# Graph convolution with attention mixing and top-two expert feed-forward on nodes

A Trainium2 kernel in Tile, and a series of changes to it. Each change is traced through the code, then its result is given.

Phase 1 normalises the 12500 node rows into `xnt`, builds degrees and `dinv`, and fills the four `zt` arrays in DRAM with zeros. Phase 2 walks 391 groups of up to four edge tiles: PE builds messages from one-hot products, and Pool adds them into `zt` by indirect accumulating DMAs, while a weighted `fill` list interleaves the attention sums and the weight preparation. Phase 3 sums the four `zt` parts per 256-row unit, adds the self-loop term, runs the node layers, routes every node to two experts, and sends the rows to `slots`. `pair_steps` then runs each expert tile as split float32r matmuls with high and low halves. Tile draws the waits from the order of the code, save where phase 3 changes them by hand, as with `apart` and `after`; phase 3 also names SP and PE in a manual schedule.

## The inputs

The reference program's inputs, by name, type and shape:

~~~text
x: float32 [12500, 256]
src: int32 [200000]
dst: int32 [200000]
edge_weight: float32 [200000]
L0_gnn_W: float32 [256, 256]
L0_gnn_b: float32 [256]
L0_gnn_W1: float32 [256, 256]
L0_gnn_b1: float32 [256]
L0_gnn_W2: float32 [256, 256]
L0_gnn_b2: float32 [256]
L0_mix_w_qkv: float32 [256, 768]
L0_mix_b_qkv: float32 [768]
L0_mix_kln_g: float32 [32]
L0_mix_kln_b: float32 [32]
L0_mix_vln_g: float32 [32]
L0_mix_vln_b: float32 [32]
L0_mix_w1: float32 [256, 256]
L0_mix_b1: float32 [256]
L0_mix_w2: float32 [256, 256]
L0_mix_b2: float32 [256]
L0_ffn_gamma: float32 [256]
L0_ffn_beta: float32 [256]
L0_ffn_Wr: float32 [256, 8]
L0_ffn_br: float32 [8]
L0_ffn_W1: float32 [8, 256, 512]
L0_ffn_b1: float32 [8, 512]
L0_ffn_W2: float32 [8, 512, 256]
L0_ffn_b2: float32 [8, 256]
~~~

## The kernel

This version passes the check below. Parts that the changes do not touch are left out, as marked.

~~~python
import numpy as np
import concourse.bass as bass
import concourse.tile as tile
from concourse import mybir
F32 = mybir.dt.float32
I32 = mybir.dt.int32
BF = mybir.dt.bfloat16
FR = mybir.dt.float32r
AF = mybir.ActivationFunctionType
OP = mybir.AluOpType
AX = mybir.AxisListType
N = 12500
D = 256
E = 200000
NB = 98
NP = NB * 128
NR = NP + 256
LAST = N - (NB - 1) * 128
T = 1563
TP = E - (T - 1) * 128
GT = 4
NG = (T + GT - 1) // GT
NZ = 4
EPS = 1e-5
HEADS, HC = 8, 32
NE = 8
H = 512
CAP = NP + 256
NS = NE * CAP
PW = D + 1 + NE
BB = 7
NBB = NB // BB
BW = D + NE
PRE = 2
LA = 4
STAGES = (4, 6, 8, 10, 12, NBB)
KS = [(2 * a * BB * 128 - NE * 255) // 256 for a in STAGES[:-1]] + [(2 * N + NE * 255) // 256]
ND = 3
NX = 3
WAIT = 9
SK = 2
W2AT = 5
RATE = 1.5
LN_ = 8
DR, DA = 112, 16
LF = 1.1
OB = 5
LQ = 4
DQ = 5
LAG = 7
def nodes(b):
    return LAST if b == NB - 1 else 128
def build(tc, nc, d):
    from contextlib import ExitStack
    PSUM, DRAM = bass.MemoryType.PSUM, bass.MemoryType.DRAM
    ve, ac, gp, pe, sp = nc.vector, nc.scalar, nc.gpsimd, nc.tensor, nc.sync
    out = d['out']
    es = ExitStack()
    with es:
        es.enter_context(tc.manual_schedule(engines={mybir.EngineType.SP}))
        cst = es.enter_context(tc.tile_pool(name="cst", bufs=1))
        dr = es.enter_context(tc.tile_pool(name="dr", bufs=1, space=DRAM))
        xnt = dr.tile([NR, D], F32, name="xnt")
        dvt = dr.tile([NR, 1], F32, name="dvt")
        clt = dr.tile([T, 128], I32, name="clt")
        rwt = dr.tile([T, 128], F32, name="rwt")
        zt = [dr.tile([NR, D], F32, name=f"zt{k}") for k in range(NZ)]
        bst = dr.tile([NP, BW], F32, name="bst")
        xTt = dr.tile([128, 2, NP], F32, name="xTt")
        w1t = dr.tile([NE * 128, 2 * H + 4], F32, name="w1t")
        slots = dr.tile([NS + 256, PW], F32, name="slots")
        b2t = dr.tile([3, NE * D], BF, name="b2t")
        def ct(shape, name, dt=F32):
            return cst.tile(shape, dt, name=name)
        e12 = ExitStack()
        c12 = e12.enter_context(tc.tile_pool(name="c12", bufs=1))
        low = c12.tile([128, 128], F32, name="low")
        bdm = c12.tile([128, 128], F32, name="bdm")
        hd4 = c12.tile([128, 4], F32, name="hd4")
        sums = c12.tile([128, 2, 2], F32, name="sums")
        zer = c12.tile([128, D], F32, name="zer")
# ... lines 82 to 90 left out
        with tc.tile_pool(name="ini", bufs=1) as ini:
            ti = ini.tile([128, 128], I32, name="ti")
            gp.iota(ti, pattern=[[1, 128]], base=0, channel_multiplier=0)
            ve.tensor_copy(iot, ti)
            pi = ini.tile([128, 1], I32, name="pi")
            gp.iota(pi, pattern=[[0, 1]], base=0, channel_multiplier=1)
            ve.tensor_copy(pid, pi)
            hf = ini.tile([128, 128], F32, name="hf")
            hp = ini.tile([128, 1], F32, name="hp")
# ... lines 100 to 117 left out
        onf = c12.tile([128, 128], F32, name="onf")
# ... lines 119 to 131 left out
        with e12:
            edg = e12.enter_context(tc.tile_pool(name="edg", bufs=1))
            ed = edg.tile([128, 3, T], F32, name="ed")
            rel = edg.tile([128, T], F32, name="rel")
            bsi = edg.tile([1, NG], I32, name="bsi")
            fl = edg.tile([1, 1], I32, name="fl")
# ... lines 138 to 142 left out
def rsqrt(nc, pool, out, a, shape):
    ve = nc.vector
    r = pool.tile(shape, F32, name="rsq_r")
    q = pool.tile(shape, F32, name="rsq_q")
    nc.scalar.activation(out=r, in_=a, func=AF.Sqrt)
    ve.reciprocal(r, r)
    ve.tensor_tensor(out=q, in0=r, in1=r, op=OP.mult)
    ve.tensor_tensor(out=q, in0=q, in1=a, op=OP.mult)
    ve.tensor_scalar(out=q, in0=q, scalar1=-0.5, scalar2=1.5, op0=OP.mult, op1=OP.add)
    ve.tensor_tensor(out=out, in0=r, in1=q, op=OP.mult)
def rsqrt_bits(nc, pool, out, a, shape):
    ve = nc.vector
    y = pool.tile(shape, F32, name="rsb_y")
    h = pool.tile(shape, F32, name="rsb_h")
    q = pool.tile(shape, F32, name="rsb_q")
# ... lines 158 to 165 left out
def outside(ve, pool, rel):
    of = pool.tile([128, T], F32, name="of", bufs=1)
    o2 = pool.tile([128, T], F32, name="o2", bufs=1)
    ve.tensor_single_scalar(of, rel, 0.0, op=OP.is_lt)
    ve.tensor_single_scalar(o2, rel, 128.0, op=OP.is_ge)
    ve.tensor_tensor(out=of, in0=of, in1=o2, op=OP.add)
    ve.memset(of[TP:, T - 1:T], 0.0)
    return of
class V:
    def __init__(self, m):
        self.__dict__.update(m)
def phase1(m):
# ... lines 178 to 185 left out
    with tc.tile_pool(name="p1c", bufs=1) as pc, tc.tile_pool(name="p1", bufs=3) as p1, \
            tc.tile_pool(name="p1s", bufs=3) as p1s, tc.tile_pool(name="p1x", bufs=3) as p1x, \
            tc.tile_pool(name="ldp", bufs=2, space=v.PSUM) as ldp, \
            tc.tile_pool(name="p1p", bufs=2, space=v.PSUM) as pp, tc.tile_pool(name="p1d", bufs=1, space=v.PSUM) as pd, late:
        ld = early.enter_context(tc.tile_pool(name="ld", bufs=1))
        full = rest - 1
        e0, e1 = nf * 128 * 128, (T - 1) * 128
        a = ld.tile([128, 3, nf + 1, 128], F32, name="a")
        ai = ld.tile([128, 2, nf + 1, 128], I32, name="ai")
        def edge_load(k):
            t = a[:, 2] if k == 2 else ai[:, k]
            s = d[("src", "dst", "edge_weight")[k]]
            sp.dma_start(t[:, :nf], s[0:e0].rearrange("(c t p) -> t c p", t=128, p=128))
            sp.dma_start(t[:full, nf], s[e0:e1].rearrange("(t p) -> t p", p=128))
            sp.dma_start(t[full:rest, nf, 0:TP], s[e1:E].rearrange("(t p) -> t p", p=TP))
        def edge_turn(k):
            if k < 2:
                ve.tensor_copy(a[:, k], ai[:, k])
            for c0 in range(0, nf + 1, 4):
                pt = ldp.tile([128, 4, 128], F32, name="pt")
                w = 0
                for c in range(c0, min(c0 + 4, nf + 1)):
                    n = 128 if c < nf else rest
                    pe.transpose(pt[:, c - c0, :n], a[:n, k, c], v.idn[:n, :n])
                    w += n
                ac.activation(out=ed[:, k, c0 * 128:c0 * 128 + w], in_=pt.rearrange("p c e -> p (c e)")[:, :w], func=AF.Copy)
# ... lines 212 to 219 left out
        lo = pc.tile([128, T], F32, name="lo")
        da = pc.tile([128, T], BF, name="da")
        db = pc.tile([128, T], BF, name="db")
# ... lines 223 to 232 left out
        ka = pc.tile([128, DA, nq], BF, name="ka")
        ve.tensor_copy(ka, v.iot[:, :DA, None].to_broadcast([128, DA, nq]))
        deg = pd.tile([DR, DR], F32, name="deg")
        def edge_columns():
            edge_turn(1)
        def edge_tables():
            sp.dma_start(v.clt[0:nf * 128].rearrange("(c t) p -> t c p", t=128), ai[:, 1, :nf])
            sp.dma_start(v.clt[nf * 128:], ai[:rest, 1, nf])
            sp.dma_start(v.rwt[0:nf * 128].rearrange("(c t) p -> t c p", t=128), a[:, 0, :nf])
            sp.dma_start(v.rwt[nf * 128:], a[:rest, 0, nf])
        def windows():
            fr = p1s.tile([128, 128], F32, name="fr", bufs=1)
            ve.tensor_scalar(out=fr, in0=v.iot, scalar1=0.0, scalar2=v.pid, op0=OP.mult, op1=OP.add)
            ve.tensor_single_scalar(fr, fr, 0.0, op=OP.is_equal)
            pb = ldp.tile([128, NG], F32, name="pb", bufs=1)
            pe.matmul(pb, fr, ed[:, 1, 0:T:GT], start=True, stop=True)
            bs = p1s.tile([128, NG], F32, name="bs", bufs=1)
# ... lines 250 to 252 left out
            ve.tensor_tensor(out=rel[:, :ng * GT].rearrange("p (g j) -> p g j", j=GT),
                             in0=ed[:, 1, :ng * GT].rearrange("p (g j) -> p g j", j=GT),
                             in1=bs[:, :ng, None].to_broadcast([128, ng, GT]), op=OP.subtract)
            if ng < NG:
                ve.tensor_scalar(out=rel[:, ng * GT:], in0=ed[:, 1, ng * GT:], scalar1=bs[:, ng:], scalar2=None,
                                 op0=OP.subtract)
            ve.tensor_scalar(out=ed[:, 1], in0=ed[:, 0], scalar1=-1.0, scalar2=v.spare, op0=OP.mult, op1=OP.add)
        def strays():
            of = outside(ve, late.pool, rel)
            mx = p1s.tile([128, 1], F32, name="mx", bufs=1)
            ve.tensor_reduce(out=mx, in_=of, axis=AX.X, op=OP.max)
            pm = ldp.tile([128, NG], F32, name="pb", bufs=1)[:, 0:1]
            pe.matmul(pm, v.onf, mx, start=True, stop=True)
            ve.tensor_copy(v.fl, pm[0:1])
        def zeros(i):
            zb = v.zer[:, None, :]
            rows = slice(i * BB * 128, (i + 1) * BB * 128)
            for t in v.zt:
                sp.dma_start(t[rows].rearrange("(k p) f -> p k f", p=128), zb.to_broadcast([128, BB, D]))
            if i == NBB - 1:
                for t in [v.xnt, v.out] + v.zt:
                    sp.dma_start(t[NP:].rearrange("(k p) f -> p k f", p=128), zb.to_broadcast([128, 2, D]))
                sp.dma_start(v.dvt[NP:].rearrange("(k p) o -> p (k o)", p=128), v.zer[:, 0:2])
        def change():
            early.close()
            late.pool = late.enter_context(tc.tile_pool(name="p1y", bufs=2))
        st = {}
        def ln_load(i):
            x = p1x.tile([128, BB, D], F32, name="x")
            if i == NBB - 1:
                ve.memset(x[:, BB - 1], 0.0)
                sp.dma_start(x[:, :BB - 1], d['x'][i * BB * 128:(NB - 1) * 128].rearrange("(b p) f -> p b f", p=128))
                sp.dma_start(x[:LAST, BB - 1], d['x'][(NB - 1) * 128:N])
            else:
                sp.dma_start(x, d['x'][i * BB * 128:(i + 1) * BB * 128].rearrange("(b p) f -> p b f", p=128))
            st[i] = dict(x=x)
            zeros(i)
        def ln_sum(i):
            s = st[i]
            s['sm'] = p1s.tile([128, BB], F32, name="sm")
            s['nm'] = p1s.tile([128, BB], F32, name="nm")
            s['sq'] = p1s.tile([128, BB], F32, name="sq")
            s['nb'] = p1s.tile([128, BB], F32, name="nb")
            for j in range(BB):
                jk = p1s.tile([128, D], F32, name="jk")
                ac.activation(out=jk, in_=s['x'][:, j], func=AF.Identity, accum_out=s['sm'][:, j:j + 1])
            ve.tensor_single_scalar(s['nm'], s['sm'], -1.0 / D, op=OP.mult)
            ve.tensor_single_scalar(v.mu[:, i * BB:(i + 1) * BB], s['sm'], 1.0 / D, op=OP.mult)
        def ln_sq(i):
            s = st[i]
            for j in range(BB):
                jk = p1s.tile([128, D], F32, name="jk")
                ac.activation(out=jk, in_=s['x'][:, j], func=AF.Square, bias=s['nm'][:, j:j + 1],
                              accum_out=s['sq'][:, j:j + 1])
            r = v.rs[:, i * BB:(i + 1) * BB]
            ve.tensor_scalar(out=s['sq'], in0=s['sq'], scalar1=1.0 / D, scalar2=EPS, op0=OP.mult, op1=OP.add)
            rsqrt(nc, p1s, r, s['sq'], [128, BB])
            ve.tensor_tensor(out=s['nb'], in0=s['nm'], in1=r, op=OP.mult)
        def ln_out(i):
# ... lines 312 to 317 left out
            xT = late.pool.tile([128, 2, BB * 128], F32, name="xT")
            for j in range(BB):
                pt = pp.tile([128, 2, 128], F32, name="pt")
# ... lines 321 to 335 left out
        for q in range(nd):
            t0 = q * LN_
            n = min(LN_, T - t0)
            if q % LQ == 0:
                n4 = min(nq, T - t0)
                oa = p1.tile([128, DA, nq], BF, name="oa", bufs=2)
                ob = p1.tile([128, 7, nq], BF, name="ob", bufs=2)
                wb = p1.tile([128, nq, 7], F32, name="wb", bufs=2)
# ... lines 344 to 349 left out
            ol = p1.tile([128, LN_, DR], F32, name="ol", bufs=OB)
            ow = p1.tile([128, LN_, DA, 7], F32, name="ow", bufs=OB)
# ... lines 352 to 367 left out
        dg = pc.tile([DR, DR], F32, name="dg")
        mk = pc.tile([DR, DR], F32, name="mk")
# ... lines 370 to 374 left out
        pt = pp.tile([128, 2, 128], F32, name="pt")
        pe.transpose(pt[:DR, 0, :DR], dg, v.idn[:DR, :DR])
        dT = pc.tile([DR, DR], F32, name="dT")
# ... lines 378 to 381 left out
        db_ = pc.tile([NB, 128], F32, name="db_")
        sp.dma_start(db_, v.dvt[0:NP].rearrange("(b p) o -> b (p o)", p=128))
        pt = pp.tile([128, 2, 128], F32, name="pt")
        pe.transpose(pt[:, 0, :NB], db_, v.idn[:NB, :NB])
        ve.tensor_copy(v.dinv, pt[:, 0, :NB])
class Once:
    def __init__(self, pool):
        self.pool = pool
    def tile(self, shape, dt, name):
        n = int(np.prod(shape[1:]))
        tag = next(k for k in (8, 128, 512, 1028) if n <= k)
        return self.pool.tile(shape, dt, name=name, tag=f"o{tag}_{dt}", bufs={8: 12, 128: 4, 512: 4, 1028: 1}[tag])
class Prep:
    def __init__(self, m):
        self.__dict__.update(m)
    def col(self, t, src):
        self.ac.dma_start(t, src.rearrange("(c p) -> p c", p=128))
    def wide(self, t, src):
        self.ac.dma_start(t, src.rearrange("(c p) f -> p c f", p=128))
    def ps(self, shape):
        return self.wps.tile([128, 512], F32, name="w")[:shape[0], :shape[1]]
    def transposed(self, dst, src):
        for c in range(2):
            w = self.ps([128, 256])
            for q in range(2):
                self.pe.transpose(w[:, q * 128:(q + 1) * 128], src[:, q, c * 128:(c + 1) * 128], self.idn)
            self.ve.tensor_copy(dst[:, c], w)
    def split3(self, name, row, n, r3=None):
        if r3 is None:
            r3 = self.wt.tile([3, n], BF, name=name)
        r = row
        for k in range(3):
            p = self.rows.tile([1, n], BF, name="sp", tag="row", bufs=3)
            self.ve.tensor_copy(p, r)
            self.ac.dma_start(r3[k:k + 1], p)
            if k < 2:
                f = self.rows.tile([1, n], F32, name="sf", tag="row", bufs=3)
                self.ve.tensor_copy(f, p)
                r2 = self.rows.tile([1, n], F32, name="sr", tag="row", bufs=3)
                self.ve.tensor_tensor(out=r2, in0=r, in1=f, op=OP.subtract)
                r = r2
        return r3
    def centred(self, dst, src, p):
        for k in range(2):
            part = src[:, :, HC * (k + 1):HC * (k + 2)]
            s = self.tmp.tile([128, HEADS], F32, name="cs")
            self.ve.tensor_reduce(out=s[:p], in_=part, axis=AX.X, op=OP.add)
            self.ve.tensor_single_scalar(s[:p], s[:p], 1.0 / HC, op=OP.mult)
            self.ve.tensor_tensor(out=dst[:, k], in0=part, in1=s[:p, :, None].to_broadcast([p, HEADS, HC]),
                                  op=OP.subtract)
    def kv_weights(self):
        d, ve = self.d, self.ve
        self.wqkv = self.wt.tile([128, 2, 3 * D], F32, name="wqkv")
        self.wide(self.wqkv, d['L0_mix_w_qkv'])
        self.wkv = self.wt.tile([128, 2, 2 * D], F32, name="wkv")
        for c in range(2):
            self.centred(self.wkv[:, c].rearrange("p (k h x) -> p k h x", k=2, h=HEADS),
                         self.wqkv[:, c].rearrange("p (h x) -> p h x", h=HEADS), 128)
        br = self.rows.tile([1, 3 * D], F32, name="br")
        self.ac.dma_start(br, d['L0_mix_b_qkv'].rearrange("(o f) -> o f", o=1))
        bk = self.rows.tile([1, 2 * D], F32, name="bk")
        self.centred(bk.rearrange("p (k h x) -> p k h x", k=2, h=HEADS), br.rearrange("p (h x) -> p h x", h=HEADS), 1)
        self.bkv3 = self.split3("bkv3", bk, 2 * D)
        self.acc = self.aps.tile([128, 2, 136], F32, name="acc")
    def kv_block(self, b):
# ... lines 447 to 449 left out
        if j == 0:
            self.xk = self.tmp.tile([128, 2, BB * 128], F32, name="xk")
            ac.dma_start(self.xk, self.xTt[:, :, b * 128:(b + BB) * 128])
            self.kr = self.tmp.tile([128, BB, 2 * D], F32, name="kr", tag="t14")
            self.ks = self.tmp.tile([128, BB, 4, 4], F32, name="ks")
# ... lines 455 to 461 left out
        q = self.tmp.tile([128, 512], F32, name="q")
# ... lines 463 to 466 left out
    def kv_norm(self):
# ... lines 468 to 472 left out
        rr = self.tmp.tile([128, BB, 2, 4], F32, name="rr")
        ve.tensor_tensor(out=rr, in0=s[:, :, 0:2], in1=s[:, :, 2:4], op=OP.mult)
        kn = self.tmp.tile([128, BB, 2, 132], F32, name="kn", tag="t7")
# ... lines 476 to 481 left out
    def kv_sum(self, b, kr, kn, s):
        pe = self.pe
        n = nodes(b)
        j = b % BB
        for c in range(2):
            pe.matmul(self.acc[:, c, 0:132], kr[:n, j, D + c * 128:D + (c + 1) * 128], kn[:n, j, c],
                      start=(b == 0 and c == 0), stop=False, skip_group_check=True)
            pe.matmul(self.acc[:, c, 132:136], kr[:n, j, c * 128:(c + 1) * 128], s[:n, j, c], start=False,
                      stop=(b == NB - 1 and c == 1), skip_group_check=True)
    def kv_batch(self, i):
        if i:
            prev = self.kv_norm()
        for j in range(BB):
            if i:
                self.kv_sum((i - 1) * BB + j, *prev)
            if i < NBB:
                self.kv_block(i * BB + j)
            yield
    def mix_weights(self):
        d, ve, pe = self.d, self.ve, self.pe
        t = self.once
        A = t.tile([128, 2, 136], F32, name="A")
        ve.tensor_copy(A, self.acc)
        for c in range(2):
            for o in (128, 132):
                u4 = t.tile([128, 4], F32, name="u4")
                ve.scalar_tensor_tensor(out=u4, in0=A[:, c, o:o + 4], scalar=1.0, in1=self.hd4, op0=OP.mult, op1=OP.mult,
                                        accum_out=self.sums[:, c, o // 4 - 32:o // 4 - 31])
        g = self.wt.tile([128, 4, HC], F32, name="gk")
        h = self.wt.tile([128, 4, HC], F32, name="hk")
        self.ac.dma_start(g, d['L0_mix_kln_g'][None, None, :].to_broadcast([128, 4, HC]))
        self.ac.dma_start(h, d['L0_mix_kln_b'][None, None, :].to_broadcast([128, 4, HC]))
        gv = t.tile([128, 1], F32, name="gv")
        bv = t.tile([128, 1], F32, name="bv")
# ... lines 516 to 520 left out
        bq = t.tile([128, 2], F32, name="bq")
# ... lines 522 to 525 left out
        w1 = self.wt.tile([128, 2, D], F32, name="mw1")
        self.wide(w1, d['L0_mix_w1'])
        b1 = t.tile([128, 2], F32, name="mb1")
        self.col(b1, d['L0_mix_b1'])
        wq = t.tile([128, 2, D], F32, name="wq")
        wqT = t.tile([128, 2, D], F32, name="wqT")
# ... lines 532 to 535 left out
        P = t.tile([128, 2, D], F32, name="P")
        for c in range(2):
            sm = t.tile([128, 128], F32, name="sm")
# ... lines 539 to 541 left out
            G = t.tile([128, 128], F32, name="G")
            u = t.tile([128, 128], F32, name="u")
            sv = t.tile([128, 1], F32, name="sv")
# ... lines 545 to 554 left out
        self.M = self.wt.tile([128, 2, D], F32, name="M")
# ... lines 556 to 560 left out
        self.mc = self.wt.tile([128, 2], F32, name="mc")
# ... lines 562 to 566 left out
    def node_weights(self):
        d, ve, pe = self.d, self.ve, self.pe
        t = self.once
        self.gam = self.wt.tile([128, 2], F32, name="gam")
        self.bet = self.wt.tile([128, 2], F32, name="bet")
        self.col(self.gam, d['L0_ffn_gamma'])
        self.col(self.bet, d['L0_ffn_beta'])
        wr = t.tile([128, 2, NE], F32, name="wr")
        self.wide(wr, d['L0_ffn_Wr'])
        rb = t.tile([128, NE], F32, name="rb")
# ... lines 577 to 584 left out
        for c in range(2):
            bb = t.tile([128, 128], F32, name="bb")
# ... lines 587 to 589 left out
        wa = t.tile([128, 2, D], F32, name="wa")
        wb = t.tile([128, 2, D], F32, name="wb")
        waT = t.tile([128, 2, D], F32, name="waT")
# ... lines 593 to 600 left out
        b0 = t.tile([128, 2], F32, name="gb0")
        b1 = t.tile([128, 2], F32, name="gb1")
# ... lines 603 to 609 left out
        self.mw2 = self.wt.tile([128, 2, BW], F32, name="mw2")
        for dst, name in ((self.w2e, 'L0_gnn_W2'), (self.mw2, 'L0_mix_w2')):
            w2 = t.tile([128, 2, D], F32, name="w2")
            w2T = t.tile([128, 2, D], F32, name="w2T")
# ... lines 614 to 621 left out
        self.sc = self.wt.tile([128, 3, NB], F32, name="sc")
# ... lines 623 to 626 left out
        self.ms = self.wt.tile([128, NB, NE], F32, name="ms")
        ve.tensor_tensor(out=self.ms, in0=self.mu[:, :, None].to_broadcast([128, NB, NE]),
                         in1=self.sbc[:, None, :].to_broadcast([128, NB, NE]), op=OP.mult)
        rr = t.tile([1, BW], F32, name="rr")
        r2 = t.tile([1, D], F32, name="r2")
# ... lines 632 to 634 left out
        c0 = t.tile([128, 2], F32, name="c0")
        c1 = t.tile([128, 2], F32, name="c1")
# ... lines 637 to 644 left out
    def expert_weights(self, e):
        d, ve, pe = self.d, self.ve, self.pe
        t = self.once
        o = t.tile([128, 2 * H + 4], F32, name="eo")
        w1 = o[:, 0:2 * H].rearrange("p (c f) -> p c f", c=2)
        self.wide(w1, d['L0_ffn_W1'][e])
        b1 = t.tile([128, 4], F32, name="eb1")
        self.col(b1, d['L0_ffn_b1'][e])
        w = self.ps([128, 4])
        for j in range(4):
            for c in range(2):
                pe.matmul(w[:, j:j + 1], w1[:, c, j * 128:(j + 1) * 128], self.bet[:, c:c + 1], start=(c == 0), stop=(c == 1))
        ve.tensor_tensor(out=o[:, 2 * H:], in0=w, in1=b1, op=OP.add)
        for c in range(2):
            ve.tensor_scalar(out=w1[:, c], in0=w1[:, c], scalar1=self.gam[:, c:c + 1], scalar2=None, op0=OP.mult)
        self.ac.dma_start(self.w1t[e * 128:(e + 1) * 128], o)
        b2 = t.tile([1, D], F32, name="eb2")
        self.ac.dma_start(b2, d['L0_ffn_b2'][e][None, :])
        self.split3(None, b2, D, self.b2t[:, e * D:(e + 1) * D])
    def mix_load(self, k):
        n = min(512, NP - k * 512)
        t2 = self.tmp.tile([128, 2, 1024], F32, name="t2", tag="t14")
# ... lines 667 to 670 left out
        last = (k * 4 + nb == NB)
        nf = nb - 1 if last else nb
        r0 = k * 512
        if last:
# ... lines 675 to 679 left out
    def mix_hidden(self, k):
# ... lines 681 to 687 left out
        self.gT = self.tmp.tile([128, 2, 512], F32, name="gT", tag="t7")
# ... lines 689 to 694 left out
    def mix_block(self, b):
# ... lines 696 to 705 left out
        xr = t.tile([128, D], F32, name="xr", bufs=3)
        ac.activation(out=xr, in_=self.xb[:, j], func=AF.Identity, scale=sc[:, 0, b:b + 1], bias=sc[:, 1, b:b + 1])
        o = t.tile([128, BW], F32, name="o", bufs=5)
# ... lines 709 to 713 left out
class Edges:
    def __init__(self, m):
        self.__dict__.update(m)
        self.G = {}
        self.e3 = self.e12.enter_context(self.tc.tile_pool(name="e3", bufs=LA + 1))
        self.e2 = self.e12.enter_context(self.tc.tile_pool(name="e2", bufs=3))
    @staticmethod
    def tiles(g):
        return range(g * GT, min(T, g * GT + GT))
    def load(self, g, scales=True):
        s = self.G[g] = {}
        n = len(self.tiles(g)) * 128
        s['r'] = r = self.sp.value_load(self.bsi[0:1, g:g + 1], min_val=0, max_val=N - 1)
        s['rb'] = self.e3.tile([128, GT * 128], F32, name="rb")
        s['xw'] = self.e3.tile([128, D], F32, name="xw")
        self.sp.dma_start(s['rb'][:, :n], self.rwt[g * GT:g * GT + n // 128].rearrange("(o t) p -> o (t p)", o=1)
                          .to_broadcast([128, n]))
        self.sp.dma_start(s['xw'], self.xnt[bass.ds(r, 128), :])
        if scales:
            self.load_scales(g)
    def load_scales(self, g):
        s = self.G[g]
        s['dw'] = self.e3.tile([128, 1], F32, name="dw")
        self.sp.dma_start(s['dw'], self.dvt[bass.ds(s['r'], 128), :])
    def onehots(self, g):
        ve, e2 = self.ve, self.e2
        s = self.G[g]
        s['oh'] = e2.tile([128, GT, 128], F32, name="oh")
        s['sm'] = e2.tile([128, GT, 128], F32, name="sm")
        cnt = e2.tile([128, GT], F32, name="cnt")
# ... lines 744 to 752 left out
        tt = e2.tile([128, GT], F32, name="tt")
        ve.scalar_tensor_tensor(out=tt[:, :n], in0=cnt[:, :n], scalar=1.0, in1=self.ed[:, 1, sl], op0=OP.is_gt, op1=OP.mult)
        s['ix'] = self.e3.tile([128, GT], I32, name="ix", bufs=8)
        ve.tensor_tensor(out=s['ix'][:, :n], in0=tt[:, :n], in1=self.ed[:, 0, sl], op=OP.add)
    def expand(self, g):
        s = self.G[g]
        n = len(self.tiles(g))
        pb = self.bps.tile([128, GT, 128], F32, name="pb")
        for j in range(n):
            self.pe.matmul(pb[:, j], s['oh'][:, j], s['sm'][:, j], start=True, stop=True)
        s['b'] = self.e2.tile([128, GT, 128], F32, name="b")
        self.ac.activation(out=s['b'][:, :n], in_=pb[:, :n], func=AF.Copy, scale=s['dw'])
    def send(self, g):
        s = self.G.pop(g)
        n = len(self.tiles(g))
        ms = self.e2.tile([128, GT, D], F32, name="ms")
        for j0 in range(0, n, 2):
            k = min(2, n - j0)
            pm = self.mps.tile([128, 2, D], F32, name="pm")
            for j in range(k):
                self.pe.matmul(pm[:, j], s['b'][:, j0 + j], s['xw'], start=True, stop=True)
            self.ac.activation(out=ms[:, j0:j0 + k], in_=pm[:, :k], func=AF.Copy)
        for j, t in enumerate(self.tiles(g)):
            self.gp.indirect_dma_start(out=self.zt[t % NZ][:, :],
                                       out_offset=bass.IndirectOffsetOnAxis(ap=s['ix'][:, j:j + 1], axis=0),
                                       in_=ms[:, j], in_offset=None, compute_op=OP.add,
                                       bounds_check=NR - 1, oob_is_err=True)
def phase2(m):
    v = V(m)
    tc, eg = v.tc, v.eg
    with tc.tile_pool(name="wt", bufs=1) as wt, tc.tile_pool(name="mt", bufs=2) as tmp, tc.tile_pool(name="on", bufs=1) as on, \
            tc.tile_pool(name="bps", bufs=2, space=v.PSUM) as bps, tc.tile_pool(name="mps", bufs=2, space=v.PSUM) as mps, \
            tc.tile_pool(name="wps", bufs=3, space=v.PSUM) as wps, tc.tile_pool(name="aps", bufs=1, space=v.PSUM) as aps:
        pr = Prep(dict(m, wt=wt, tmp=tmp, once=Once(on), rows=on, wps=wps, aps=aps))
        eg.bps, eg.mps = bps, mps
        kv = [it for i in range(NBB + 1) for it in [pr.kv_batch(i)] * BB]
        kv = [(lambda it: next(it, None), (it,), 3) for it in kv]
        fill = [(pr.kv_weights, (), 1)]
        fill += kv[:BB * 2]
        fill.append((pr.node_weights, (), 3))
        kv = kv[BB * 2:]
        for e in range(NE):
            fill += kv[:BB + 3]
            kv = kv[BB + 3:]
            fill.append((pr.expert_weights, (e,), 1))
        fill += kv
        fill.append((pr.mix_weights, (), 3))
        for k in range((NB + 3) // 4):
            fill.append((pr.mix_hidden, (k,), 3))
            for b in range(k * 4, min(NB, k * 4 + 4)):
                fill.append((pr.mix_block, (b,), 1))
        total = sum(w for _, _, w in fill)
        at = pos = 0
        for g in range(NG + LA):
# ... lines 807 to 812 left out
            if 0 <= g - LA < NG:
                eg.send(g - LA)
            while pos < len(fill) and at * (NG + LA) < total * (g + 1):
                f, a, w = fill[pos]
                f(*a)
                at += w
                pos += 1
def stragglers(m):
# ... lines 821 to 823 left out
    with tc.tile_pool(name="sl", bufs=2) as sl, \
            tc.tile_pool(name="sps", bufs=2, space=v.PSUM) as sps:
        flag = nc.values_load(v.fl[0:1, 0:1], min_val=0, max_val=128)
        with tc.If(flag > 0):
            of = outside(ve, sl, v.rel)
            with tc.For_i(0, T, 1) as i:
                c3 = sl.tile([128, 3], F32, name="c3")
                ve.tensor_copy(c3, v.ed[:, :, bass.ds(i, 1)].rearrange("p k o -> p (k o)"))
                o1 = sl.tile([128, 1], F32, name="o1")
                ve.tensor_copy(o1, of[:, bass.ds(i, 1)])
                ci = sl.tile([128, 1], I32, name="ci")
                sp.dma_start(ci, v.clt[bass.ds(i, 1), :].rearrange("o p -> p o"))
                rb = sl.tile([128, 128], F32, name="rb1")
                sp.dma_start(rb, v.rwt[bass.ds(i, 1), :].to_broadcast([128, 128]))
                g = sl.tile([128, D], F32, name="g")
                dv = sl.tile([128, 1], F32, name="dv")
# ... lines 840 to 845 left out
                dm = sl.tile([128, 128], F32, name="dm")
                cn = sl.tile([128, 1], F32, name="cn")
# ... lines 848 to 850 left out
                tt = sl.tile([128, 1], F32, name="tt1")
                ve.scalar_tensor_tensor(out=tt, in0=cn, scalar=1.0, in1=c3[:, 1:2], op0=OP.is_gt, op1=OP.mult)
                ix = sl.tile([128, 1], I32, name="ix1")
                ve.tensor_tensor(out=ix, in0=tt, in1=c3[:, 0:1], op=OP.add)
                ps = sps.tile([128, D], F32, name="ps1")
                pe.matmul(ps, dm, g, start=True, stop=True)
                ms = sl.tile([128, D], F32, name="ms1")
# ... lines 858 to 860 left out
def phase3(m):
# ... lines 862 to 864 left out
    def stage(i):
        return next(p for p, n in enumerate(STAGES) if i < n)
    def apart(ins, *groups):
        for g in groups:
            tc.declare_no_dep(ins.ins, group=g, reason="other rows")
    def after(ins, done):
        for x in done:
            tc.add_manual_dep(ins.ins, x.name, mybir.DependencyInfo(mybir.DependencyClass.Sync, mybir.DependencyReason.DATA),
                              reason="rows of its stage")
# ... lines 874 to 876 left out
    with tc.tile_pool(name="r", bufs=1) as r, \
            tc.tile_pool(name="nl", bufs=ND) as nl, tc.tile_pool(name="nt", bufs=2) as nt, \
            tc.tile_pool(name="ns", bufs=2) as ns, tc.tile_pool(name="nq", bufs=1) as nq, \
            tc.tile_pool(name="fl", bufs=2) as fl, tc.tile_pool(name="ft", bufs=2) as ft, \
            tc.tile_pool(name="np1", bufs=1, space=v.PSUM) as np1, tc.tile_pool(name="np2", bufs=2, space=v.PSUM) as np2, \
            tc.tile_pool(name="fp1", bufs=1, space=v.PSUM) as fp1, \
            tc.manual_schedule(engines={mybir.EngineType.SP, mybir.EngineType.PE}):
        w2h = r.tile([128, NE, 4, D], FR, name="w2h")
        w2l = r.tile([128, NE, 4, D], FR, name="w2l")
        b23 = r.tile([3, NE * D], BF, name="b23")
        run = r.tile([128, NE], F32, name="run")
        rowb = r.tile([128, NE], F32, name="rowb")
        pw = r.tile([1, NE], I32, name="pw")
        def big(shape):
            w = fl.tile([128, 2 * H + 4], F32, name="w")[:, 0:int(np.prod(shape))]
            return w.rearrange("p (a b) -> p a b", b=shape[1])
        def pad_rows():
            p = fl.tile([128, 2, PW], F32, name="x")
            ve.memset(p, 0.0)
            for j in range(2):
                ve.tensor_single_scalar(p[:, j, D:D + 1], v.spare, float(j * 128), op=OP.add)
            return p
        def w2_load(e):
            w = big([4, D])
            sp.dma_start(w, d['L0_ffn_W2'][e].rearrange("(c p) f -> p c f", p=128))
            ve.tensor_copy(w2h[:, e], w)
            ve.tensor_tensor(out=w2l[:, e], in0=w, in1=w2h[:, e], op=OP.subtract)
        U, X = {}, {}
        def load(u):
            s = U[u] = {}
            rows = slice(u * 256, (u + 1) * 256)
            for k in range(NZ):
                s[k] = nl.tile([128, 2, D], F32, name=f"z{k}")
                sp.dma_start(s[k], v.zt[k][rows].rearrange("(b p) f -> p b f", p=128))
            s['xn'] = nl.tile([128, 2, D], F32, name="xn", bufs=NX)
            sp.dma_start(s['xn'], v.xnt[rows].rearrange("(b p) f -> p b f", p=128))
        def load_base(u):
            s = U[u]
            s['bs'] = nl.tile([128, 2, BW], F32, name="bs")
            sp.dma_start(s['bs'], v.bst[u * 256:(u + 1) * 256].rearrange("(b p) f -> p b f", p=128))
        def node_turn(u):
            s = U[u]
            z0, z1, z2, z3 = (s[k] for k in range(NZ))
            ve.tensor_tensor(out=z0, in0=z0, in1=z1, op=OP.add)
            ve.tensor_tensor(out=z2, in0=z2, in1=z3, op=OP.add)
            ve.tensor_tensor(out=z0, in0=z0, in1=z2, op=OP.add)
            for j in range(2):
                b = u * 2 + j
                ve.scalar_tensor_tensor(out=z0[:, j], in0=s['xn'][:, j], scalar=v.dinv[:, b:b + 1], in1=z0[:, j],
                                        op0=OP.mult, op1=OP.add)
                ac.activation(out=z0[:, j], in_=z0[:, j], func=AF.Copy, scale=v.dinv[:, b:b + 1])
            pz = np1.tile([128, 2, 2, 128], F32, name="pz")
            for j in range(2):
                for c in range(2):
                    pe.transpose(pz[:, c, j], z0[:, j, c * 128:(c + 1) * 128], v.idn)
            s['zT'] = nt.tile([128, 2, 256], F32, name="zT", bufs=1)
            ac.activation(out=s['zT'], in_=pz.rearrange("p c j n -> p c (j n)"), func=AF.Copy)
        def node_hidden(u):
            s = U[u]
            ph = np1.tile([128, 2, 256], F32, name="nh")
            s['hT'] = nt.tile([128, 2, 256], F32, name="hT", bufs=SK - 1)
            for o in range(2):
                for c in range(2):
                    pe.matmul(ph[:, o], v.wg[:, c, o * 128:(o + 1) * 128], s['zT'][:, c], start=(c == 0), stop=(c == 1))
            for o in range(2):
                ac.activation(out=s['hT'][:, o], in_=ph[:, o], func=AF.Relu, bias=v.bg[:, o:o + 1])
        def node_out(u, j):
            s = U[u]
            i, k = divmod(u * 2 + j, BB)
            if k == 0:
                X[i] = dict(xe=ns.tile([128, BB, PW], F32, name="xe", bufs=3), mv=ns.tile([128, BB, 2], F32, name="mv"))
            x = X[i]
            px = np2.tile([128, BW], F32, name="px")
# ... lines 950 to 952 left out
            st = nt.tile([128, 6], F32, name="st")
# ... lines 954 to 957 left out
        def t(name, w=BB):
            return nq.tile([128, w], F32, name=name)
        def t8(name):
            return nq.tile([128, BB, NE], F32, name=name)
        def bc(a):
            return a[:, :, None].to_broadcast([128, BB, NE])
        def b8(a):
            return a[:, None, :].to_broadcast([128, BB, NE])
# ... lines 966 to 984 left out
        def choose(i):
# ... lines 986 to 988 left out
            for k in range(2):
                mk, eq, ik = t(f"mk{k}"), t8(f"eq{k}"), t(f"ik{k}")
                ok = ns.tile([128, BB, NE], F32, name=f"ok{k}")
# ... lines 992 to 1002 left out
            se = s['se'] = ns.tile([128, BB, NE], BF, name="se")
# ... lines 1004 to 1026 left out
        def normed(i, j):
            s = X[i]
            ac.activation(out=s['xe'][:, j, 0:D], in_=s['xe'][:, j, 0:D], func=AF.Identity, scale=s['rr'][:, j:j + 1],
                          bias=s['nb'][:, j:j + 1])
        def places(i):
            s = X[i]
            se = s['se']
            pp = np2.tile([128, 2, BB, NE], F32, name="pp", tag="px")
# ... lines 1035 to 1045 left out
            for k in range(2):
# ... lines 1047 to 1049 left out
                qi = ns.tile([128, BB], I32, name=f"qi{k}")
                ve.tensor_copy(qi, qs)
                s['qi'].append(qi)
        def dispatch(i, j):
            s = X[i]
            n = nodes(i * BB + j)
            for k in range(2):
                ins = gp.indirect_dma_start(out=v.slots[:, :],
                                            out_offset=bass.IndirectOffsetOnAxis(ap=s['qi'][k][:n, j:j + 1], axis=0),
                                            in_=s['xe'][:n, j], in_offset=None, bounds_check=NS - 1, oob_is_err=True)
                p = stage(i)
                apart(ins, "sent", *[f"load{q}" for q in range(p)])
                tc.add_to_no_dep_group("sent", ins.ins)
                tc.add_to_no_dep_group(f"sent{p}", ins.ins)
                sent[p].append(ins.ins)
# ... lines 1065 to 1085 left out
        P = {}
        taken = r.tile([128, NE], F32, name="taken")
        def table(p):
# ... lines 1089 to 1091 left out
            def t(x, w, dt=F32):
                return nq.tile([128, w], dt, name=x)
            def b3(a):
                return a[:, :, None].to_broadcast([128, n, NE])
            def b8(a):
                return a[:, None, :].to_broadcast([128, n, NE])
            ti = r.tile([1, 3, n], I32, name=f"ti{p}")
            ei = r.tile([128, n], F32, name=f"ei{p}")
# ... lines 1100 to 1122 left out
            ex, g8, rw = nq.tile([128, n, NE], F32, name="ex"), nq.tile([128, n, NE], F32, name="g8"), t("rw", n)
# ... lines 1124 to 1142 left out
        def pads():
            p = pad_rows()
            for e in range(NE):
                q = sp.value_load(pw[0:1, e:e + 1], min_val=0, max_val=NS - 256)
                ins = sp.dma_start(v.slots[bass.ds(q, 256), :].rearrange("(k p) f -> p k f", p=128), p)
                apart(ins, "sent", "pads", *[f"load{q}" for q in range(ns_ - 1)])
                tc.add_to_no_dep_group("pads", ins.ins)
                sent[-1].append(ins.ins)
        def fload(i):
            s = P[i]
            k = s['k']
            if k == 0 and s['p'] == ns_ - 1:
                pads()
            q = sp.value_load(s['ti'][0:1, 0, k:k + 1], min_val=0, max_val=NS)
            s['x'] = fl.tile([128, 2, PW], F32, name="x")
            ins = sp.dma_start(s['x'], v.slots[bass.ds(q, 256), :].rearrange("(k p) f -> p k f", p=128))
            p = s['p']
            apart(ins, *[f"sent{q}" for q in range(p + 1, ns_)])
            tc.add_to_no_dep_group(f"load{p}", ins.ins)
            if k == 0:
                after(ins, sent[p])
            q = sp.value_load(s['ti'][0:1, 1, k:k + 1], min_val=0, max_val=(NE - 1) * 128)
            s['w'] = fl.tile([128, 2 * H + 4], F32, name="w")
            sp.dma_start(s['w'], v.w1t[bass.ds(q, 128), :])
        def split(i, half):
            s = P[i]
            w = s['w'][:, 0:2 * H].rearrange("p (c k f) -> p c k f", c=2, k=2)[:, :, half]
            wh = s[f'wh{half}'] = ft.tile([128, 2, H // 2], FR, name="wh", bufs=3)
            wl = s[f'wl{half}'] = ft.tile([128, 2, H // 2], FR, name="wl", bufs=3)
            ve.tensor_copy(wh, w)
            ve.tensor_tensor(out=wl, in0=w, in1=wh, op=OP.subtract)
            if not half:
                s['b1'] = ft.tile([128, 4], F32, name="b1", bufs=3)
                ve.tensor_copy(s['b1'], s['w'][:, 2 * H:])
        def turn(i):
            s = P[i]
            pz = fp1.tile([128, 2, 2, 128], F32, name="fz")
            for j in range(2):
                for c in range(2):
                    pe.transpose(pz[:, c, j], s['x'][:, j, c * 128:(c + 1) * 128], v.idn)
            pz = pz.rearrange("p c j n -> p c (j n)")
            s['xh'] = ft.tile([128, 2, 256], FR, name="xh")
            s['xl'] = ft.tile([128, 2, 256], FR, name="xl")
            ac.activation(out=s['xh'], in_=pz, func=AF.Copy)
            ve.tensor_tensor(out=s['xl'], in0=pz, in1=s['xh'], op=OP.subtract)
            s['g'] = ft.tile([128, 2], F32, name="g")
            s['ix'] = fl.tile([128, 2], I32, name="ix", bufs=8)
            for j in range(2):
                jk = ft.tile([128, NE], F32, name="jk")
                ve.scalar_tensor_tensor(out=jk, in0=v.io8, scalar=s['ei'][:, s['k']:s['k'] + 1], in1=s['x'][:, j, D + 1:],
                                        op0=OP.is_equal, op1=OP.mult, accum_out=s['g'][:, j:j + 1])
            ve.tensor_copy(s['ix'], s['x'][:, :, D])
        def hidden(i, half):
            s = P[i]
            ph = fp1.tile([128, 2, 256], F32, name=f"ph{half}")
            h = ft.tile([128, 2, 256], F32, name="h")
            hh = s[f'hh{half}'] = ft.tile([128, 2, 256], FR, name="hh", bufs=3)
            hl = s[f'hl{half}'] = ft.tile([128, 2, 256], FR, name="hl", bufs=3)
            wh, wl = s[f'wh{half}'], s[f'wl{half}']
            for o in range(2):
                n = 0
                for c in range(2):
                    for w, x in ((wh, s['xh']), (wh, s['xl']), (wl, s['xh'])):
                        pe.matmul(ph[:, o], w[:, c, o * 128:(o + 1) * 128], x[:, c], start=(n == 0), stop=(n == 5))
                        n += 1
            for o in range(2):
                b = half * 2 + o
                ac.activation(out=hh[:, o], in_=ph[:, o], func=AF.Gelu, bias=s['b1'][:, b:b + 1])
                ac.activation(out=h[:, o], in_=ph[:, o], func=AF.Gelu, bias=s['b1'][:, b:b + 1])
            ve.tensor_tensor(out=hl, in0=h, in1=hh, op=OP.subtract)
        def result(i):
            s = P.pop(i)
            q = pe.value_load(s['ti'][0:1, 2, s['k']:s['k'] + 1], min_val=0, max_val=NE - 1)
            py = fp1.tile([128, 2, D], F32, name="py")
            wh = w2h.rearrange("p e c f -> p (e c f)")
            wl = w2l.rearrange("p e c f -> p (e c f)")
            y = fl.tile([128, 2, D], F32, name="y", bufs=3)
# ... lines 1220 to 1243 left out
        def node_steps():
# ... lines 1245 to 1254 left out
            def advance():
                while routes:
                    i = next(routes[0], -1)
                    if i is None:
                        return None
                    routes.pop(0)
                    if i >= 0:
                        return i
            for u in range(nu + SK):
# ... lines 1264 to 1273 left out
                if u < nu:
                    node_turn(u)
                    if 0 < u and u + ND - 1 < nu:
                        load(u + ND - 1)
                if u + ND - SK < nu:
                    load_base(u + ND - SK)
                if W2AT <= u < W2AT + NE:
                    w2_load(u - W2AT)
# ... lines 1282 to 1286 left out
        def pair_steps():
# ... lines 1288 to 1290 left out
            split(0, 0)
            turn(0)
            yield
            for i in range(n + 1):
                if i < n:
                    split(i, 1)
# ... lines 1297 to 1305 left out
                if i + 1 < n:
                    split(i + 1, 0)
# ... lines 1308 to 1313 left out
        for i in node_steps():
            if i is not None and i >= 0 and i + 1 in STAGES:
                soon.append([WAIT, 3 * KS[stage(i)] - 5])
            if soon and soon[0][0] == 0:
                ready = soon.pop(0)[1]
# ... lines 1319 to 1327 left out
_INS = ['x', 'src', 'dst', 'edge_weight',
# ... lines 1329 to 1332 left out
def kernel(**inputs):
# ... lines 1334 to 1337 left out
    for name in _INS:
        a = np.ascontiguousarray(inputs[name])
        arrays[f"in_{name}"] = a
        d[name] = nc.dram_tensor(f"in_{name}", a.shape, mybir.dt.from_np(a.dtype), kind="ExternalInput").ap()
    d['out'] = nc.dram_tensor("out_0", (NR, D), F32, kind="ExternalOutput").ap()
# ... lines 1343 to 1347 left out
~~~

## The check

Each version is built for the chip and then run in the instruction-level simulator with its race detector on. The run must end, and the outputs must be finite and agree with the reference within bounds. A version can fail by a data race (a PSUM bank conflict among them), a semaphore race, a deadlock, NaN or inf, wrong values, a read of memory that it has not written, or a refusal by the build. The simulator fills memory that was never written with NaN and refuses most reads of bytes that still belong to an earlier tile. Tile gives a tile its slot at its first write; tiles of one tag take their slots in the order in which the code first writes them, while other ready work may be reordered; a deadlock over slots is found when the kernel is built.

## Change 1, to the kernel above

~~~diff
--- before.py
+++ after.py
@@ -37,6 +37,7 @@
 KS = [(2 * a * BB * 128 - NE * 255) // 256 for a in STAGES[:-1]] + [(2 * N + NE * 255) // 256]
 ND = 3
 NX = 3
+NW = 2
 WAIT = 9
 SK = 2
 W2AT = 5
@@ -67,7 +68,8 @@
         zt = [dr.tile([NR, D], F32, name=f"zt{k}") for k in range(NZ)]
         bst = dr.tile([NP, BW], F32, name="bst")
         xTt = dr.tile([128, 2, NP], F32, name="xTt")
-        w1t = dr.tile([NE * 128, 2 * H + 4], F32, name="w1t")
+        w1t = dr.tile([NE * 128, 4 * H], F32, name="w1t")
+        b1t = dr.tile([NE * 128, 4], F32, name="b1t")
         slots = dr.tile([NS + 256, PW], F32, name="slots")
         b2t = dr.tile([3, NE * D], BF, name="b2t")
         def ct(shape, name, dt=F32):
@@ -389,8 +391,8 @@
         self.pool = pool
     def tile(self, shape, dt, name):
         n = int(np.prod(shape[1:]))
-        tag = next(k for k in (8, 128, 512, 1028) if n <= k)
-        return self.pool.tile(shape, dt, name=name, tag=f"o{tag}_{dt}", bufs={8: 12, 128: 4, 512: 4, 1028: 1}[tag])
+        tag = next(k for k in (8, 128, 512, 1024) if n <= k)
+        return self.pool.tile(shape, dt, name=name, tag=f"o{tag}_{dt}", bufs={8: 12, 128: 4, 512: 4, 1024: 1}[tag])
 class Prep:
     def __init__(self, m):
         self.__dict__.update(m)
@@ -645,8 +647,7 @@
     def expert_weights(self, e):
         d, ve, pe = self.d, self.ve, self.pe
         t = self.once
-        o = t.tile([128, 2 * H + 4], F32, name="eo")
-        w1 = o[:, 0:2 * H].rearrange("p (c f) -> p c f", c=2)
+        w1 = t.tile([128, 2, H], F32, name="ew1")
         self.wide(w1, d['L0_ffn_W1'][e])
         b1 = t.tile([128, 4], F32, name="eb1")
         self.col(b1, d['L0_ffn_b1'][e])
@@ -654,10 +655,15 @@
         for j in range(4):
             for c in range(2):
                 pe.matmul(w[:, j:j + 1], w1[:, c, j * 128:(j + 1) * 128], self.bet[:, c:c + 1], start=(c == 0), stop=(c == 1))
-        ve.tensor_tensor(out=o[:, 2 * H:], in0=w, in1=b1, op=OP.add)
+        ve.tensor_tensor(out=b1, in0=w, in1=b1, op=OP.add)
+        self.ac.dma_start(self.b1t[e * 128:(e + 1) * 128], b1)
         for c in range(2):
             ve.tensor_scalar(out=w1[:, c], in0=w1[:, c], scalar1=self.gam[:, c:c + 1], scalar2=None, op0=OP.mult)
-        self.ac.dma_start(self.w1t[e * 128:(e + 1) * 128], o)
+        wh = t.tile([128, 2, H], FR, name="ewh")
+        ve.tensor_copy(wh, w1)
+        ve.tensor_tensor(out=w1, in0=w1, in1=wh, op=OP.subtract)
+        for k, x in enumerate((wh.bitcast(F32), w1)):
+            self.ac.dma_start(self.w1t[e * 128:(e + 1) * 128, k * 2 * H:(k + 1) * 2 * H], x.rearrange("p c f -> p (c f)"))
         b2 = t.tile([1, D], F32, name="eb2")
         self.ac.dma_start(b2, d['L0_ffn_b2'][e][None, :])
         self.split3(None, b2, D, self.b2t[:, e * D:(e + 1) * D])
@@ -888,8 +894,7 @@
         rowb = r.tile([128, NE], F32, name="rowb")
         pw = r.tile([1, NE], I32, name="pw")
         def big(shape):
-            w = fl.tile([128, 2 * H + 4], F32, name="w")[:, 0:int(np.prod(shape))]
-            return w.rearrange("p (a b) -> p a b", b=shape[1])
+            return fl.tile([128] + shape, F32, name="w2", bufs=1)
         def pad_rows():
             p = fl.tile([128, 2, PW], F32, name="x")
             ve.memset(p, 0.0)
@@ -1162,18 +1167,11 @@
             if k == 0:
                 after(ins, sent[p])
             q = sp.value_load(s['ti'][0:1, 1, k:k + 1], min_val=0, max_val=(NE - 1) * 128)
-            s['w'] = fl.tile([128, 2 * H + 4], F32, name="w")
-            sp.dma_start(s['w'], v.w1t[bass.ds(q, 128), :])
-        def split(i, half):
-            s = P[i]
-            w = s['w'][:, 0:2 * H].rearrange("p (c k f) -> p c k f", c=2, k=2)[:, :, half]
-            wh = s[f'wh{half}'] = ft.tile([128, 2, H // 2], FR, name="wh", bufs=3)
-            wl = s[f'wl{half}'] = ft.tile([128, 2, H // 2], FR, name="wl", bufs=3)
-            ve.tensor_copy(wh, w)
-            ve.tensor_tensor(out=wl, in0=w, in1=wh, op=OP.subtract)
-            if not half:
-                s['b1'] = ft.tile([128, 4], F32, name="b1", bufs=3)
-                ve.tensor_copy(s['b1'], s['w'][:, 2 * H:])
+            s['w'] = fl.tile([128, 2, 2, H], FR, name="w", bufs=NW)
+            qg = gp.value_load(s['ti'][0:1, 1, k:k + 1], min_val=0, max_val=(NE - 1) * 128)
+            gp.dma_start(s['w'].rearrange("p k c f -> p (k c f)"), v.w1t[bass.ds(qg, 128), :])
+            s['b1'] = fl.tile([128, 4], F32, name="b1", bufs=4)
+            sp.dma_start(s['b1'], v.b1t[bass.ds(q, 128), :])
         def turn(i):
             s = P[i]
             pz = fp1.tile([128, 2, 2, 128], F32, name="fz")
@@ -1198,7 +1196,7 @@
             h = ft.tile([128, 2, 256], F32, name="h")
             hh = s[f'hh{half}'] = ft.tile([128, 2, 256], FR, name="hh", bufs=3)
             hl = s[f'hl{half}'] = ft.tile([128, 2, 256], FR, name="hl", bufs=3)
-            wh, wl = s[f'wh{half}'], s[f'wl{half}']
+            wh, wl = (s['w'][:, k, :, half * 256:half * 256 + 256] for k in range(2))
             for o in range(2):
                 n = 0
                 for c in range(2):
@@ -1288,12 +1286,10 @@
             n = KS[-1]
             fload(0)
             fload(1)
-            split(0, 0)
             turn(0)
             yield
             for i in range(n + 1):
                 if i < n:
-                    split(i, 1)
                     hidden(i, 0)
                     yield
                 if i + 1 < n:
@@ -1303,8 +1299,6 @@
                     yield
                 if i + 2 < n:
                     fload(i + 2)
-                if i + 1 < n:
-                    split(i + 1, 0)
                 if i < n:
                     hidden(i, 1)
                     yield
~~~

The high/low split of the expert `W1` weights moves from `split` into `expert_weights`, and `fload` fetches both parts as float32r through a `gp` DMA. Two things are to be checked: whether each `w` slot under `NW = 2` can be freed although `fload(i + 2)` precedes `hidden(i, 1)`, and whether the `w1t` rows reach `wh` and `wl` as correctly rounded halves.

`fload(0)` and `fload(1)` fill both `w` slots. The `w` tile of pair `i` is accessed by its Pool DMA, 12 matmuls of `hidden(i, 0)` and 12 of `hidden(i, 1)`. The Pool DMA in `fload(i + 2)` waits for the last 12. On PE, `hidden(i, 1)` reads only tiles of pair `i`, and the first reader of the new tile, `hidden(i + 2, 0)`, comes later. Pool is not in `engines={mybir.EngineType.SP, mybir.EngineType.PE}`, so the waiting load is not a step of either fixed order. On SP, `b1` with `bufs=4` reuses the slot of pair `i - 2`, whose readers come earlier. Every `w` and `b1` slot is freed, and in `w2_load` the single `w2` slot is freed by the two `ve` reads of the call before it.

In `expert_weights`, `ew1` and `ewh` have tags that differ by dtype, so one slot each is enough. Columns 0 to 1023 of `w1t` receive the rounded `wh`, and 1024 to 2047 the float32 difference. The Trainium skill's page "DMA: Bandwidth & Descriptors" says that a float32r destination always casts and needs GpSimd; `gp.dma_start` satisfies that. The cast keeps `wh` and rounds the low part once, as `split` did. `half * 256` selects the former columns.

Verdict: it passes the check.

Result: the version passed the check.

## Change 2, to the kernel above

~~~diff
--- before.py
+++ after.py
@@ -31,12 +31,13 @@
 BB = 7
 NBB = NB // BB
 BW = D + NE
+G0 = 60
+S0, SW = 2, 4
 PRE = 2
 LA = 4
 STAGES = (4, 6, 8, 10, 12, NBB)
 KS = [(2 * a * BB * 128 - NE * 255) // 256 for a in STAGES[:-1]] + [(2 * N + NE * 255) // 256]
-ND = 3
-NX = 3
+ND = 4
 WAIT = 9
 SK = 2
 W2AT = 5
@@ -267,7 +268,7 @@
         def zeros(i):
             zb = v.zer[:, None, :]
             rows = slice(i * BB * 128, (i + 1) * BB * 128)
-            for t in v.zt:
+            for t in v.zt[1:]:
                 sp.dma_start(t[rows].rearrange("(k p) f -> p k f", p=128), zb.to_broadcast([128, BB, D]))
             if i == NBB - 1:
                 for t in [v.xnt, v.out] + v.zt:
@@ -429,6 +430,14 @@
             self.ve.tensor_single_scalar(s[:p], s[:p], 1.0 / HC, op=OP.mult)
             self.ve.tensor_tensor(out=dst[:, k], in0=part, in1=s[:p, :, None].to_broadcast([p, HEADS, HC]),
                                   op=OP.subtract)
+    def self_loops(self, i):
+        rows = slice(i * BB * 128, (i + 1) * BB * 128)
+        y = self.tmp.tile([128, BB, D], F32, name="y", tag="t7")
+        self.ac.dma_start(y, self.xnt[rows].rearrange("(b p) f -> p b f", p=128))
+        for j in range(BB):
+            b = i * BB + j
+            self.ac.activation(out=y[:, j], in_=y[:, j], func=AF.Copy, scale=self.dinv[:, b:b + 1])
+        self.ac.dma_start(self.zt[0][rows].rearrange("(b p) f -> p b f", p=128), y)
     def kv_weights(self):
         d, ve = self.d, self.ve
         self.wqkv = self.wt.tile([128, 2, 3 * D], F32, name="wqkv")
@@ -773,7 +782,7 @@
                 self.pe.matmul(pm[:, j], s['b'][:, j0 + j], s['xw'], start=True, stop=True)
             self.ac.activation(out=ms[:, j0:j0 + k], in_=pm[:, :k], func=AF.Copy)
         for j, t in enumerate(self.tiles(g)):
-            self.gp.indirect_dma_start(out=self.zt[t % NZ][:, :],
+            self.gp.indirect_dma_start(out=self.zt[t % NZ if g >= G0 else 1 + t % (NZ - 1)][:, :],
                                        out_offset=bass.IndirectOffsetOnAxis(ap=s['ix'][:, j:j + 1], axis=0),
                                        in_=ms[:, j], in_offset=None, compute_op=OP.add,
                                        bounds_check=NR - 1, oob_is_err=True)
@@ -787,16 +796,14 @@
         eg.bps, eg.mps = bps, mps
         kv = [it for i in range(NBB + 1) for it in [pr.kv_batch(i)] * BB]
         kv = [(lambda it: next(it, None), (it,), 3) for it in kv]
-        fill = [(pr.kv_weights, (), 1)]
-        fill += kv[:BB * 2]
+        fill = [(lambda: None, (), SW) for _ in range(S0)]
+        fill += [(pr.self_loops, (i,), SW) for i in range(NBB)]
+        fill.append((pr.kv_weights, (), 1))
+        fill += kv
         fill.append((pr.node_weights, (), 3))
-        kv = kv[BB * 2:]
+        fill.append((pr.mix_weights, (), 3))
         for e in range(NE):
-            fill += kv[:BB + 3]
-            kv = kv[BB + 3:]
             fill.append((pr.expert_weights, (e,), 1))
-        fill += kv
-        fill.append((pr.mix_weights, (), 3))
         for k in range((NB + 3) // 4):
             fill.append((pr.mix_hidden, (k,), 3))
             for b in range(k * 4, min(NB, k * 4 + 4)):
@@ -908,8 +915,6 @@
             for k in range(NZ):
                 s[k] = nl.tile([128, 2, D], F32, name=f"z{k}")
                 sp.dma_start(s[k], v.zt[k][rows].rearrange("(b p) f -> p b f", p=128))
-            s['xn'] = nl.tile([128, 2, D], F32, name="xn", bufs=NX)
-            sp.dma_start(s['xn'], v.xnt[rows].rearrange("(b p) f -> p b f", p=128))
         def load_base(u):
             s = U[u]
             s['bs'] = nl.tile([128, 2, BW], F32, name="bs")
@@ -922,8 +927,6 @@
             ve.tensor_tensor(out=z0, in0=z0, in1=z2, op=OP.add)
             for j in range(2):
                 b = u * 2 + j
-                ve.scalar_tensor_tensor(out=z0[:, j], in0=s['xn'][:, j], scalar=v.dinv[:, b:b + 1], in1=z0[:, j],
-                                        op0=OP.mult, op1=OP.add)
                 ac.activation(out=z0[:, j], in_=z0[:, j], func=AF.Copy, scale=v.dinv[:, b:b + 1])
             pz = np1.tile([128, 2, 2, 128], F32, name="pz")
             for j in range(2):
~~~

The self-loop term moves from `node_turn` into `self_loops`, which writes `zt[0]` in place of its zero fill, while the fill list is reordered and `ND` becomes 4. Two things are to be checked: whether every `self_loops` write of `zt[0]` precedes the first `send` that adds there under `G0`, and whether the reordered weight steps still follow what they read.

The 14 `self_loops` calls cover 14 × 896 = 12544 = `NP` rows, and `zeros` still clears `zt[0]` from `NP` on. The `fill` weights sum to 8 + 56 + 1 + 315 + 3 + 3 + 8 + 75 + 98 = 567 over `NG + LA` = 395 turns. The last `self_loops` entry stands at `at` = 60, and 60 × 395 = 23700 is first below 567 × (g + 1) at g = 41. Below `G0` = 60, `1 + t % (NZ - 1)` gives only 1 to 3, so `send(60)`, at g = 64, is the first to add to `zt[0]`. The Trainium skill's page "DMA: Bandwidth & Descriptors" asks that an accumulate wait for an earlier DMA on its bytes; Tile draws that wait from this code order. The starting value `xnt` times `dinv` is the term taken from `node_turn`.

`kv_weights` precedes all 105 `kv` entries, which end with `kv_sum(97, ...)` in batch 14. `mix_weights` reads `acc` after them. `node_weights` sets `gam` and `bet` before any `expert_weights`, and the `mix_hidden` and `mix_block` entries come last. Each reader follows its writer. With `ND` = 4, `load(u + ND - 1)` still reuses the `z` slots of unit u - 1, which the earlier `node_turn(u - 1)` reads.

Verdict: it passes the check.

Result: the version passed the check.

## Change 3, on top of change 1

~~~diff
--- before.py
+++ after.py
@@ -660,10 +660,11 @@
         for c in range(2):
             ve.tensor_scalar(out=w1[:, c], in0=w1[:, c], scalar1=self.gam[:, c:c + 1], scalar2=None, op0=OP.mult)
         wh = t.tile([128, 2, H], FR, name="ewh")
+        wl = t.tile([128, 2, H], FR, name="ewl")
         ve.tensor_copy(wh, w1)
-        ve.tensor_tensor(out=w1, in0=w1, in1=wh, op=OP.subtract)
-        for k, x in enumerate((wh.bitcast(F32), w1)):
-            self.ac.dma_start(self.w1t[e * 128:(e + 1) * 128, k * 2 * H:(k + 1) * 2 * H], x.rearrange("p c f -> p (c f)"))
+        ve.tensor_tensor(out=wl, in0=w1, in1=wh, op=OP.subtract)
+        for k, x in enumerate((wh, wl)):
+            self.ac.dma_start(self.w1t[e * 128:(e + 1) * 128, k * 2 * H:(k + 1) * 2 * H], x.bitcast(F32).rearrange("p c f -> p (c f)"))
         b2 = t.tile([1, D], F32, name="eb2")
         self.ac.dma_start(b2, d['L0_ffn_b2'][e][None, :])
         self.split3(None, b2, D, self.b2t[:, e * D:(e + 1) * D])
~~~

The low part of the expert weights gets its own float32r tile `ewl` instead of overwriting `w1`, and both parts are stored bitcast. Two things are to be checked: whether the values in `w1t` stay the same high and low parts after the `gp` load, and whether `ewh` and `ewl` can both hold slots of their `Once` tag while the subtraction runs.

`ve.tensor_copy(wh, w1)` writes the rounded high part, and the subtraction now writes the rounded low part into the `FR` tile `wl`. `x.bitcast(F32)` makes each store a float32 to float32 copy of the same bytes, which the `ac` queue may carry. The Trainium skill's page "DMA: Bandwidth & Descriptors" says that a float32r destination casts; both halves are already rounded when `gp` loads them, so the cast leaves them alone. The values would stay the same.

`wh` and `wl` each have 2 × 512 = 1024 elements per partition and dtype `FR`. `Once.tile` therefore gives both the tag built from `f"o{tag}_{dt}"` with 1024 and float32r, and `bufs` is 1. `ewh` takes the only slot at `ve.tensor_copy(wh, w1)`. The first write of `ewl` is `ve.tensor_tensor(out=wl, in0=w1, in1=wh, op=OP.subtract)`, which needs that slot.

A tile is released only after all its accessors, and that same subtraction reads `wh`. The subtraction waits for the release of `ewh`, and the release waits for the subtraction: two tiles, one slot. `ew1` also stays held, so the build deadlocks in the first `expert_weights`.

Verdict: it deadlocks.

Result: the version deadlocked.

~~~text
DeadlockException: Deadlock detected!
Tile ew1_9701 (needed by I-9702, InstDMACopy from kernel.py::402) is waiting for a slot of tag 'o1024_dt.float32' of pool 'on' (bufs=1); all of that tag's slots are held by ew1_8070.
Tile ewl_8088 (needed by I-8090, InstTensorTensor from kernel.py::665) is waiting for a slot of tag 'o1024_dt.float32r' of pool 'on' (bufs=1); all of that tag's slots are held by ewh_8087.
Tile xk_10979 (needed by I-10980, InstDMACopy from kernel.py::454) is waiting for a slot of tag 'xk' (without tag= or offset=, a tile's tag is its name) of pool 'mt' (bufs=2); all of that tag's slots are held by xk_8759, xk_9948.
If the tiles on a line above must be live at the same time, raise bufs= for their tag or give some of them another tag.
  line 1338, in kernel: with tile.TileContext(nc) as tc:
~~~

## Change 4, on top of change 2

~~~diff
--- before.py
+++ after.py
@@ -796,14 +796,16 @@
         eg.bps, eg.mps = bps, mps
         kv = [it for i in range(NBB + 1) for it in [pr.kv_batch(i)] * BB]
         kv = [(lambda it: next(it, None), (it,), 3) for it in kv]
-        fill = [(lambda: None, (), SW) for _ in range(S0)]
-        fill += [(pr.self_loops, (i,), SW) for i in range(NBB)]
-        fill.append((pr.kv_weights, (), 1))
+        fill = [(pr.kv_weights, (), 1)]
+        fill += kv[:BB * 2]
+        fill.append((pr.node_weights, (), 3))
+        kv = kv[BB * 2:]
+        for e in range(NE):
+            fill += kv[:BB + 3]
+            kv = kv[BB + 3:]
+            fill.append((pr.expert_weights, (e,), 1))
         fill += kv
-        fill.append((pr.node_weights, (), 3))
         fill.append((pr.mix_weights, (), 3))
-        for e in range(NE):
-            fill.append((pr.expert_weights, (e,), 1))
         for k in range((NB + 3) // 4):
             fill.append((pr.mix_hidden, (k,), 3))
             for b in range(k * 4, min(NB, k * 4 + 4)):
~~~

The fill list of `phase2` is put back to the original interleaving of weight and `kv_batch` steps, without the `S0` placeholders and `self_loops` entries. Two things are to be checked: whether `mix_weights` still follows the last `kv_sum` into `acc`, and whether every row of `zt[0]` that `send` adds to or phase 3's `load` reads has been given its starting value.

The restored list puts 14 `kv` entries after `kv_weights`, then `node_weights`, then 8 × 10 = 80 entries between the experts. The remaining 105 - 94 = 11 follow by `fill += kv`, and the seven of batch 14, which run `kv_sum` for blocks 91 to 97, are among them. `mix_weights` is appended after these, so `acc` is complete when it is copied.

In the version it starts from, `zeros` clears `for t in v.zt[1:]`; `zt[0]` gets zeros only from row `NP` on. Rows 0 to 12543 of `zt[0]` received their starting value from the 14 `self_loops` entries, which this diff deletes. `send` for groups from `G0` = 60 on only adds to existing rows, and NaN plus a message stays NaN. In phase 3, `load(0)` reads rows 0 to 255 of `v.zt[0]`, which hold NaN throughout.

There is a second fault: `node_turn` no longer adds the self-loop, so that term is lost as well. The NaN is met first, since `load` reads the rows before `node_turn` uses them.

Verdict: it produces NaN or inf.

Result: the version produced NaN or inf.

~~~text
NonfiniteError: zt0_66 has 65536 nan elements, 100%
~~~
